# A change to a kernel

A Trainium2 kernel in raw Bass for eight cores. Each change is traced through the code before it is run; then its result is given, and at the end why.

## The inputs

From the reference program:

~~~python
kernel_name = 'mk_recurrent_d1_jaxref_2048_cb9241'
def setup_inputs(seed: int = 0):
    np.random.seed(seed)
    _w = jnp.asarray
    def _L0_attn_setup():
        import jax, jax.numpy as jnp
        import numpy as np
        B, L, DM, H, N = (4, 4096, 2048, 32, 128)
        HD = DM // H
        key = jax.random.key(seed)
        ks = jax.random.split(key, 6)
        x = jax.random.normal(ks[0], (B, L, DM), dtype=jnp.float32)
        Wx = jax.random.normal(ks[1], (DM, 2 * N + H), dtype=jnp.float32) * 0.02
        Wg = jax.random.normal(ks[2], (DM, DM), dtype=jnp.float32) * 0.02
        bg = jnp.zeros((DM,), dtype=jnp.float32)
        Wo = jax.random.normal(ks[3], (DM, DM), dtype=jnp.float32) * 0.02
        A = -1.0 + 0.1 * jax.random.normal(ks[4], (H, N), dtype=jnp.float32)
        Dp = jnp.ones((H,), dtype=jnp.float32)
        return {'x': x, 'Wx': Wx, 'Wg': Wg, 'bg': bg, 'Wo': Wo, 'A': A, 'Dp': Dp}
    _L0_attn_in = _L0_attn_setup()
    def _L0_ffn_setup():
        import jax, jax.numpy as jnp
        import numpy as np
        DIM = 2048
        INNER = 8192
        EPS_RMS = 1e-06
        EPS_Q = 1e-05
        def simple_rms_norm(x, dim):
            rms = jnp.sqrt(jnp.mean(x * x, axis=-1, keepdims=True) + EPS_RMS)
            return x / rms * dim ** (-0.5)
        def activation_quant(x):
            scale = 127.0 / jnp.clip(jnp.max(jnp.abs(x), axis=-1, keepdims=True), EPS_Q)
            return jnp.clip(jnp.round(x * scale), -128, 127) / scale
        def weight_quant(w):
            return jnp.sign(w) * jnp.mean(jnp.abs(w))
        def bit_linear(x, w, b, dim_in):
            x_norm = simple_rms_norm(x, dim_in)
            x_q = activation_quant(x_norm)
            w_q = weight_quant(w)
            return jnp.einsum('bsd,od->bso', x_q, w_q) + b
        key = jax.random.key(seed)
        k1, k2, k3, k4, k5 = jax.random.split(key, 5)
        bound1 = 1.0 / np.sqrt(DIM)
        bound2 = 1.0 / np.sqrt(INNER)
        return {'x': jax.random.normal(k1, (4, 2048, DIM), dtype=jnp.float32), 'w1': jax.random.uniform(k2, (INNER, DIM), jnp.float32, -bound1, bound1), 'b1': jax.random.uniform(k3, (INNER,), jnp.float32, -bound1, bound1), 'w2': jax.random.uniform(k4, (DIM, INNER), jnp.float32, -bound2, bound2), 'b2': jax.random.uniform(k5, (DIM,), jnp.float32, -bound2, bound2)}
    _L0_ffn_in = _L0_ffn_setup()
    _d = {
        "L0_attn_x": _L0_attn_in["x"],
        "L0_attn_Wx": _L0_attn_in["Wx"],
        "L0_attn_Wg": _L0_attn_in["Wg"],
        "L0_attn_bg": _L0_attn_in["bg"],
        "L0_attn_Wo": _L0_attn_in["Wo"],
        "L0_attn_A": _L0_attn_in["A"],
        "L0_attn_Dp": _L0_attn_in["Dp"],
        "L0_ffn_w1": _L0_ffn_in["w1"],
        "L0_ffn_b1": _L0_ffn_in["b1"],
        "L0_ffn_w2": _L0_ffn_in["w2"],
        "L0_ffn_b2": _L0_ffn_in["b2"],
    }
    _x0 = _d["L0_attn_x"]
    _d["L0_attn_x"] = jax.random.normal(jax.random.fold_in(jax.random.key(seed), 1), (4, 2048, 2048), dtype=_x0.dtype)
    del _x0
    return _d
~~~

## The kernel

This version passes the check below. Parts that the changes do not touch are left out, as marked.

~~~python
import numpy as np
import ml_dtypes
from contextlib import ExitStack
import concourse.bass as bass
import concourse.mybir as mybir
from concourse.bass_utils import run_bass_kernel_spmd
F32 = mybir.dt.float32
BF16 = mybir.dt.bfloat16
I32 = mybir.dt.int32
AF = mybir.ActivationFunctionType
ALU = mybir.AluOpType
AX = mybir.AxisListType
B_, T, D = 4, 2048, 2048
H, N, HD = 32, 128, 64
INNER = 8192
TOWN = 1024
NCORES = 8
SQD = float(np.sqrt(D))
MAGIC = 12582912.0
def build_program():
    nc = bass.Bass("TRN2", target_bir_lowering=False)
    def dram(name, shape, dt, kind="ExternalInput"):
        return nc.dram_tensor(name, shape, dt, kind=kind).ap()
# ... lines 24 to 33 left out
    w2_hbm = dram("w2blk", [64, 128, 2048], F32)
# ... lines 35 to 41 left out
    S2_hbm = dram("S2sc", [24, 128, 512], F32, "Internal")
    s_hbm = dram("ssc", [32, 128, 512], F32, "Internal")
    al2_hbm = dram("al2sc", [1, 128], F32, "Internal")
    EARLY = [[(0, 0)], [(0, 1)], [(1, 0), (1, 1), (0, 2)], [(1, 2), (0, 3), (1, 3)],
             [(2, 0), (2, 1), (0, 4), (1, 4)], [(2, 2), (2, 3), (0, 5), (1, 5)],
             [(2, 4), (2, 5), (0, 6), (1, 6)], [(2, 6), (0, 7), (1, 7), (2, 7)]]
    NE = sum(len(tile) for tile in EARLY)
    GROUPS = [g for tile in EARLY for g in tile] + [(ib, t) for ib in range(3, 16) for t in range(8)]
    BLOCK_END = [max(n for n, g in enumerate(GROUPS) if g[0] == ib) + 1 for ib in range(16)]
    def early_groups(L):
        first = sum(len(g) for g in EARLY[:L])
        return range(first, first + len(EARLY[L]))
    def sign_of(n):
        return 4 * (n // 8 + 1) + (n % 8) // 2 if n % 2 == 0 and n // 8 < 15 else None
    def resum_of(n):
        return (n - 65) // 4 if n >= 65 and n % 4 == 1 else None
    def own_turn(n):
        return n - 32 if 32 <= n < 40 else None
    def other_factors_of(n):
        if n in (32, 36):
            return 8 + (n - 32) // 4
        return 10 + (n - 44) // 2 if 44 <= n < 56 and n % 2 == 0 else None
    def other_turn(n):
        return 8 + (n - 41) // 2 if 41 <= n < 56 and n % 2 else None
    def turn_of(n):
        return own_turn(n) if own_turn(n) is not None else other_turn(n)
    def proj_step(n):
        return n - 56 if 56 <= n < 60 else None
    U0 = 61
    def unit_of(n):
        return n - U0 if U0 <= n < U0 + 64 else None
    def weigh_of(n):
        return (n - U0 - 4) // 2 if n >= U0 + 4 and (n - U0) % 2 == 0 else None
    def ysum_of(n):
        return (n - U0 - 6) // 2 if n >= U0 + 6 and (n - U0) % 2 == 0 else None
# ... lines 77 to 85 left out
    PLACE1 = {q: i for i, (q, sg, _) in enumerate(ORDER1) if sg}
    REPLACE1 = {q: i for i, (q, sg, _) in enumerate(ORDER1) if not sg}
    ORDER2 = []
    for q in range(64):
        ORDER2.append((q, True, q < 48))
        if 16 <= q < 48 and q % 2:
            ORDER2.append((48 + (q - 16) // 2, False, True))
    SIGNS2 = [sum(s for _, s, _ in ORDER2[:i + 1]) for i in range(len(ORDER2))]
    SUMS2 = [sum(a for _, _, a in ORDER2[:i + 1]) for i in range(len(ORDER2))]
    PLACE2 = {q: i for i, (q, sign, _) in enumerate(ORDER2) if sign}
    LAST_SUM = max(i for i in range(len(ORDER2)) if ORDER2[i][2])
    def sums_upto(q):
        return [i for i in range(PLACE2[q] + 1) if ORDER2[i][2]]
    def f2_tile_end(db, t):
        return 8 * (16 * db + 15) + t + 1 if db < 3 else 8 * 60 + 4 * (t + 1)
    with ExitStack() as ctx:
        base = nc.sbuf_base
        base = (base + 31) // 32 * 32
        def sb(name, at, cols, dt):
            return nc.alloc_sbuf_tensor_at(name, [128, cols], dt, offset=base + at)
        KB = 1024
# ... lines 107 to 114 left out
        a1col = sb("a1col", 1664, 24, F32)
        alphas = sb("alphas", 1760, 96, F32)
        aw1 = sb("aw1", 2176, 128, F32)
# ... lines 118 to 157 left out
        w2f = [sb(f"w2f{i}", (6 + 8 * i) * KB, 2048, F32) for i in range(3)]
        sg2 = [sb(f"sg2_{i}", at * KB, 2048, BF16) for i, at in enumerate((30, 34, 102, 106))]
        b2B = [sb(f"b2B{i}", (118 + 2 * i) * KB, 512, F32) for i in range(2)]
        al2B = sb("al2B", 3584, 128, F32)
        zb8 = [sb(f"zb8_{i}", (126 + 2 * i) * KB, 512, F32) for i in range(8)]
        zb = [sb(f"zb{i}", at * KB, 512, F32) for i, at in enumerate((110, 112, 114, 116, 122, 124))]
        sin = [sb(f"sin{i}", (126 + 2 * i) * KB, 512, F32) for i in range(4)]
        xin = [sb(f"xin{i}", (134 + 2 * i) * KB, 512, F32) for i in range(4)]
        sin8 = [sb(f"sin8_{i}", (6 + 2 * i) * KB, 512, F32) for i in range(8)]
        xin8 = [sb(f"xin8_{i}", (22 + 2 * i) * KB, 512, F32) for i in range(4)]
        pm = ctx.enter_context(nc.psum_tensor("pm", [128, 4096], F32))
        pmb = pm.bitcast(BF16)
        def S(name):
            return ctx.enter_context(nc.semaphore(name))
# ... lines 172 to 203 left out
        sgn2, abs2, f2_done = S("sgn2"), S("abs2"), S("f2_done")
        ev2_dve, ev2_act = S("ev2_dve"), S("ev2_act")
        S2_out = [S(f"S2_out{i}") for i in range(8)]
        al2_v, al2_out, al2_in = S("al2_dve"), S("al2_out"), S("al2_in")
        b2_in = [S(f"b2_in{i}") for i in range(2)]
        z_in = [S(f"z_in{i}") for i in range(6)]
        s_in = [S(f"s_in{i}") for i in range(4)]
        xf_in = [S(f"xf_in{i}") for i in range(4)]
        s8_in, x8_in = [S(f"s8_in{i}") for i in range(8)], [S(f"x8_in{i}") for i in range(8)]
        fz_done, si_done, ms_done, ax_done = S("fz_done"), S("si_done"), S("ms_done"), S("ax_done")
        o_out = [S(f"o_out{i}") for i in range(6)]
        block = ctx.enter_context(nc.Block())
        def bank(b):
            return pm[:, b * 512:(b + 1) * 512]
        def bank_bf(b):
            return pmb[:, b * 1024:(b + 1) * 1024]
        def w2_ready(i):
            first = PLACE2[48]
            if i < first:
                return w2_in[i % 3], 16 * (i // 3 + 1)
            return w2p_in[i % 3], 16 * ((i - first) // 3 + 1)
        def s_place(v):
            return sin[v % 4] if v < 24 else sin8[v - 24]
        def x_place(v):
            return xin[v % 4] if v < 24 else xin8[v - 24] if v < 28 else xin[v - 28]
        def s_ready(v):
            return (s_in[v % 4], 16 * (v // 4 + 1)) if v < 24 else (s8_in[v - 24], 16)
        def x_ready(v):
            return (xf_in[v % 4], 16 * (v // 4 + 1)) if v < 24 else (x8_in[v - 24], 16)
        def gate_banks(c):
            return pm[:, 3072:4096] if c % 2 else pm[:, 0:1024]
        def spread_banks(c):
            return pm[:, 2048:3072] if c % 2 else pm[:, 1024:2048]
        def sl_of(ib):
            return sl[ib] if ib < 4 else sl[ib % 2]
        def xl_ready(L):
            if L < 3:
                return xh_in[L], 16
            if L < 8:
                return xo_in[L % 3], 16 * (L // 3)
            return x_in[L % 2], 16 * ((L - 8) // 2 + 1)
        def x_tile(L):
            return xo[L % 3] if L < 8 else xt[L % 2]
        def normed_tile(L):
            return xno[L] if L < 8 else xnb[L % 2]
        def w1_ready(i):
            return w1_in[i % 3], 16 * (i // 3 + 1)
        def wo_of(t):
            return range((0, 10, 18, 25, 32)[min(t, 4)], (10, 18, 25, 32, 32)[min(t, 4)])
        def wo_bank(u):
            return bank((0, 1, 2, 3, 6, 7)[u % 6])
        def by_chunks(dst, i, half):
            return dst.rearrange("p (k t) -> p k t", k=16)[:, 8 * half:8 * half + 8, i * 128:(i + 1) * 128]
        def src_bank(b):
            return bank_bf(b).rearrange("p (k t) -> p k t", k=8)
        @block.sync
        def _(e):
# ... lines 261 to 282 left out
                        e.wait_ge(q2_done, 8 * (t - 1) + 2 * c + 2)
                    e.dma_start(out=row[:, c * 2048:(c + 1) * 2048].rearrange("p (b i) -> p b i", b=4),
                                in_=S1_hbm[t, 4 * c:4 * c + 4].rearrange("b p i -> p b i")).then_inc(row_in[c], 16)
            e.wait_ge(z_done, 32)
            def b2_load(db):
                e.dma_start(out=b2B[db % 2][:], in_=b2B_hbm[:, db * 512:(db + 1) * 512]).then_inc(b2_in[db % 2], 16)
            def final_loads(v):
                db, t = v // 8, v % 8
                if v in (8, 16):
                    e.wait_ge(fz_done, v)
                    b2_load(db + 1)
                if v == 0:
                    for i in range(8):
                        e.wait_ge(S2_out[i], 16 * 3)
                if db < 3:
                    if v >= 6:
                        e.wait_ge(o_out[v % 6], 16 * (v // 6))
                    e.dma_start(out=zb[v % 6][:], in_=S2_hbm[v]).then_inc(z_in[v % 6], 16)
                    if v >= 4:
                        e.wait_ge(ms_done, v - 3)
                elif v == 24:
                    e.wait_ge(sgn2, 64)
                e.dma_start(out=s_place(v)[:], in_=s_hbm[v]).then_inc(s_ready(v)[0], 16)
                if 4 <= v < 24:
                    e.wait_ge(ax_done, v - 3)
                if v == 28:
                    e.wait_ge(ax_done, 24)
                e.dma_start(out=x_place(v)[:],
                            in_=x_hbm[TOWN + t * 128:TOWN + (t + 1) * 128, db * 512:(db + 1) * 512]
                            ).then_inc(x_ready(v)[0], 16)
            def store_out(v):
                e.wait_ge(ax_done, v + 1)
                e.dma_start(out=out_hbm[(v % 8) * 128:(v % 8 + 1) * 128, (v // 8) * 512:(v // 8 + 1) * 512],
                            in_=zb[v % 6][:]).then_inc(o_out[v % 6], 16)
            for i in range(PLACE2[48]):
                if i >= 3:
                    e.wait_ge(sgn2, SIGNS2[i - 3])
                    e.wait_ge(abs2, SUMS2[i - 3])
                e.dma_start(out=w2f[i % 3][:], in_=w2_hbm[ORDER2[i][0]]).then_inc(w2_in[i % 3], 16)
                if i == 8:
                    e.wait_ge(q2_done, 64)
                    for j in range(3):
                        e.wait_ge(s_out[j], 16 * (11, 11, 10)[j])
                    b2_load(0)
                    b2_load(1)
            for v in range(32):
                final_loads(v)
                if v >= 3:
                    store_out(v - 3)
            for v in range(29, 32):
                store_out(v)
            for b in range(6):
                e.wait_ge(o_out[b], 16 * (6 if b < 2 else 5))
        @block.scalar
        def _(e):
            for dst, src in ((eyeb, eyeb_hbm), (At, At_hbm), (Dpc, Dpc_hbm), (bgc, bgc_hbm), (onehot, onehot_hbm)):
                e.dma_start(out=dst[:], in_=src).then_inc(const_in, 16)
            e.dma_start(out=maskc[:64], in_=maskc_hbm).then_inc(const_in, 16)
            def sign1(q):
                ib, i = q // 4, PLACE1[q]
                if q % 4 == 0 and ib >= 4:
                    e.wait_ge(f1_done, BLOCK_END[ib - 4 if ib < 6 else ib - 2])
                e.wait_ge(*w1_ready(i))
                e.activation(out=sl_of(ib)[:, (q % 4) * 2048:(q % 4 + 1) * 2048], in_=w1f[i % 3][:],
                             func=AF.Sign).then_inc(sgn1, 1)
            def resum(q):
                i = REPLACE1[q]
                e.wait_ge(*w1_ready(i))
                e.activation(out=w1f[i % 3][:], in_=w1f[i % 3][:], func=AF.Abs,
                             accum_out=aw1[:, q:q + 1]).then_inc(resum1, 1)
            def store1(n):
                ib, t = GROUPS[n]
                e.wait_ge((ev1_dve, ev1_act)[n % 2], n // 2 + 1)
                e.dma_start(out=S1_hbm[t, ib], in_=ev1[n % 4][:]).then_inc(s1_out[n % 4], 16)
            def evict1(n):
                if n % 2:
                    e.wait_ge(f1_done, n + 1)
                    if n >= 4:
                        e.wait_ge(s1_out[n % 4], 16 * (n // 4))
                    e.activation(out=ev1[n % 4][:], in_=bank(n % 4), func=AF.Copy).then_inc(ev1_act, 1)
                    store1(n - 1)
                    store1(n)
            def normed(L):
                o = 24 * (L % 2)
                e.wait_ge(nb_done, L + 1)
                if L >= 10:
                    e.wait_ge(tr_done, 2 * (L - 1))
                elif L >= 8:
                    e.wait_ge(v_done, 8)
                    e.wait_ge(xn_done, 8)
                e.activation(out=normed_tile(L)[:], in_=x_tile(L)[:], func=AF.Identity, scale=ls[:, o + 10:o + 11],
                             bias=ls[:, o + 12:o + 13]).then_inc(xn_done, 1)
            def evict_xn(L):
                if L == 0:
                    e.wait_ge(f1_done, max(BLOCK_END[2:4]))
                if L == 8:
                    e.wait_ge(tr_done, 16)
                e.wait_ge(tr_done, 2 * L + 1)
                e.activation(out=by_chunks(xnT_ow if L < 8 else xnT_ot, L % 8, 0), in_=src_bank(4),
                             func=AF.Copy).then_inc(evx_a, 1)
# ... lines 383 to 412 left out
            def unit(r):
                h, d, a = r // 2, d_t[r % 6], a_t[r % 3]
                e.wait_ge(dm_done, r + 1)
                e.activation(out=d[:], in_=d[:], func=AF.Ln, bias=1.0).then_inc(ln_done, 1)
                e.wait_ge(ln_done, r + 1)
                if r >= 3:
                    e.wait_ge(sc_done, r - 2)
                e.activation(out=a[:], in_=d[:], func=AF.Exp, scale=At[:, h:h + 1]).then_inc(ex_done, 1)
                e.wait_ge(ex_done, r + 1)
                e.activation(out=d[:], in_=d[:], func=AF.Square).then_inc(dd_done, 1)
            for n in range(NE, 128):
                L, p, r = other_factors_of(n), proj_step(n), unit_of(n)
# ... lines 425 to 439 left out
            for c in range(16):
                e.wait_ge(pg_done, c + 1)
                if c >= 1:
                    e.wait_ge(yf_done, c)
                e.activation(out=gt[:], in_=gate_banks(c), func=AF.Sigmoid, bias=bgc[:, c:c + 1]).then_inc(gt_done, 1)
            def wo_evict(u):
                e.wait_ge(wo_done, u + 1)
                if u >= 3:
                    e.wait_ge(s_out[u % 3], 16 * (u // 3))
                e.activation(out=sev[u % 3][:], in_=wo_bank(u), func=AF.Copy).then_inc(sev_done, 1)
                e.wait_ge(sev_done, u + 1)
                e.dma_start(out=s_hbm[u], in_=sev[u % 3][:]).then_inc(s_out[u % 3], 16)
            for t in range(8):
                us = list(wo_of(t))
                for c in range(4):
                    n = 4 * t + c
                    rc = row[:, c * 2048:(c + 1) * 2048]
                    e.wait_ge(z_done, n + 1)
                    e.activation(out=rc, in_=rc, func=AF.Gelu).then_inc(ge_done, 1)
                for c in range(4):
                    n = 4 * t + c
                    e.wait_ge(ge_done, n + 1)
                    if n >= 1:
                        e.wait_ge(sq2_done, n)
                    if c == 0 and t >= 1:
                        e.wait_ge(hst, 6 * t)
                    if c == 0 and t == 4:
                        e.wait_ge(wo_done, 32)
                    e.activation(out=k2T[t][:, 0:2048], in_=row[:, c * 2048:(c + 1) * 2048], func=AF.Square,
                                 accum_out=hs[:, c:c + 1]).then_inc(sq2_done, 1)
                if t == 7:
                    for q in range(2):
                        e.wait_ge(w2_in[q], 16)
                        e.activation(out=sg2[q][:], in_=w2f[q][:], func=AF.Sign).then_inc(sgn2, 1)
                for u in us:
                    wo_evict(u)
# ... lines 476 to 485 left out
                for p in range(8):
                    n = 8 * t + p
                    e.wait_ge(tp_done, n + 1)
                    e.activation(out=k2T[t][:, p * 1024:(p + 1) * 1024], in_=bank_bf(4 + n % 2), func=AF.Copy).then_inc(tev_done, 1)
            def silu(v):
                e.wait_ge(fz_done, v + 1)
                e.activation(out=zb[v % 6][:], in_=zb[v % 6][:], func=AF.Silu).then_inc(si_done, 1)
            for db in range(4):
                for q in range(16 * db + 3, min(64, 16 * db + 19)) if db else range(2, 19):
                    i = PLACE2[q]
                    e.wait_ge(*w2_ready(i))
                    if q < 4:
                        e.wait_ge(q2_done, 64)
                    else:
                        e.wait_ge(f2_done, 8 * (q - 3))
                    e.activation(out=sg2[q % 4][:], in_=w2f[i % 3][:], func=AF.Sign).then_inc(sgn2, 1)
                    if q >= 53:
                        for v in (2 * (q - 53), 2 * (q - 53) + 1):
                            silu(v)
                if db < 3:
                    for t in range(1, 8, 2):
                        v = 8 * db + t
                        e.wait_ge(f2_done, f2_tile_end(db, t))
                        if v >= 8:
                            e.wait_ge(S2_out[v % 8], 16 * (v // 8))
                        else:
                            for i in range(2):
                                e.wait_ge(s_out[i], 16 * 11)
                        e.activation(out=zb8[v % 8][:], in_=bank(t), func=AF.Copy).then_inc(ev2_act, 1)
            for v in range(22, 32):
                silu(v)
        @block.vector
        def _(e):
            ns = 0
            e.memset(onesf[:], 1.0).then_inc(ones_set, 1)
            def abs_sum1(q):
                i = PLACE1[q]
                e.wait_ge(*w1_ready(i))
                e.reduce_sum(out=aw1[:, q:q + 1], in_=w1f[i % 3][:], axis=AX.X, apply_absolute_value=True).then_inc(abs1, 1)
            def evict1(n):
                if n % 2 == 0:
                    e.wait_ge(f1_done, n + 1)
                    if n >= 4:
                        e.wait_ge(s1_out[n % 4], 16 * (n // 4))
                    e.tensor_copy(ev1[n % 4][:], bank(n % 4)).then_inc(ev1_dve, 1)
            def evict_xn(L):
                e.wait_ge(tr_done, 2 * L + 2)
                if L == 0:
                    e.wait_ge(f1_done, max(BLOCK_END[2:4]))
                e.tensor_copy(by_chunks(xnT_ow if L < 8 else xnT_ot, L % 8, 1), src_bank(5)).then_inc(evx_d, 1)
            def moments(L):
                o = 24 * (L % 2)
                e.wait_ge(*xl_ready(L))
                for j in range(4):
                    e.bn_stats(out=bnb[:, 6 * j:6 * j + 6], in_=x_tile(L)[:, j * 512:(j + 1) * 512]).then_inc(bn_done, 1)
                e.wait_ge(bn_done, 5 * L + 4)
                if L >= 2:
                    e.wait_ge(xn_done, L - 1)
                e.bn_aggr(out=ls[:, o + 4:o + 6], in_=bnb[:]).then_inc(bn_done, 1)
                e.wait_ge(bn_done, 5 * L + 5)
            for L in range(8):
                o = 24 * (L % 2)
                def c_(i, w=1):
                    return ls[:, o + i:o + i + w]
                def evict_early(halves):
                    ev = [n for n in early_groups(L - 1) if n % 2 == 0] if L else []
                    for n in ev[:1] if halves == 0 else ev[1:]:
                        evict1(n)
                moments(L)
                e.tensor_scalar(out=c_(7), in0=c_(5), scalar1=1e-5, scalar2=None, op0=ALU.add).then_inc(pin_done, 1)
                e.tensor_scalar(out=c_(8), in0=c_(5), scalar1=1.0 + 1e-6, scalar2=1e-11, op0=ALU.mult,
                                op1=ALU.add).then_inc(pin_done, 1)
                e.reduce_max(out=c_(2), in_=x_tile(L)[:], axis=AX.X).then_inc(mm_done, 1)
                e.wait_ge(pw_done, L + 1)
                e.scalar_tensor_tensor(out=c_(12), in0=c_(4), scalar=-1.0, in1=c_(10), op0=ALU.mult,
# ... lines 561 to 590 left out
            def other_factors(L):
                o = 24 * (L % 2)
                moments(L)
                e.tensor_scalar(out=ls[:, o + 7:o + 8], in0=ls[:, o + 5:o + 6], scalar1=1e-5, scalar2=None,
                                op0=ALU.add).then_inc(pin_done, 1)
            def other_bias(L):
                o = 24 * (L % 2)
                e.wait_ge(pw_done, L + 1)
                e.scalar_tensor_tensor(out=ls[:, o + 12:o + 13], in0=ls[:, o + 4:o + 5], scalar=-1.0,
                                       in1=ls[:, o + 10:o + 11], op0=ALU.mult, op1=ALU.mult).then_inc(nb_done, 1)
            def project(p):
                idx = (2, 3, 0, 1)[p]
                c0 = idx * 512
                e.wait_ge(e_set, p + 1)
                e.tensor_copy(ehl[:64, c0:c0 + 512], etmp[:64]).then_inc(hi_set, 1)
                e.wait_ge(hi_set, p + 1)
                e.tensor_sub(ehl[32:64, c0:c0 + 512], etmp[32:64], ehl[32:64, c0:c0 + 512]).then_inc(lo_set, 1)
                if idx >= 2:
                    e.wait_ge(pC_done, p + 1)
                    e.tensor_copy(Cfm[:, p * 512:(p + 1) * 512], bank(6)).then_inc(C_set, 1)
            def product(r):
                if r == 0:
                    e.wait_ge(eB_set, 4)
                    e.wait_ge(pE_done, 4)
                if r >= 6:
                    if r % 2:
                        e.wait_ge(py_done, (r - 5) // 2)
                    else:
                        e.wait_ge(sc_done, r - 4)
                half = r % 2
                e.wait_ge(pu_done, r + 1)
                e.tensor_mul(d_t[r % 6][:], eB[:, half * TOWN:(half + 1) * TOWN], pm[:, 2048:3072]).then_inc(dm_done, 1)
            def scan(r):
                d = d_t[r % 6]
                e.wait_ge(ex_done, r + 1)
                e.wait_ge(dd_done, r + 1)
                if r % 2:
                    e.wait_ge(sc_done, r)
                e.tensor_tensor_scan(out=d[:], data0=a_t[r % 3][:], data1=d[:],
                                     initial=d_t[(r - 1) % 6][:, TOWN - 1:TOWN] if r % 2 else 0.0,
                                     op0=ALU.mult, op1=ALU.add).then_inc(sc_done, 1)
            def weigh(h):
                e.wait_ge(sc_done, 2 * h + 2)
                if h == 0:
                    e.wait_ge(C_set, 2)
                d = d_t[(2 * h + 1) % 6]
                e.tensor_mul(d[:], d[:], Cfm[:]).then_inc(yp_done, 1)
# ... lines 638 to 658 left out
            e.wait_ge(resum1, 16)
            e.reduce_sum(out=alphas[:, 82:83], in_=aw1[:, 0:64], axis=AX.X).then_inc(al_v, 1)
            e.wait_ge(py_done, 32)
            e.tensor_copy(yhl[:64], pm[:64, 3072:4096]).then_inc(yhi_set, 1)
# ... lines 663 to 670 left out
                e.wait_ge(sf_done, c + 1)
                e.wait_ge(gt_done, c + 1)
                e.tensor_mul(yfB[:, c * TOWN:(c + 1) * TOWN], sf[:], gt[:]).then_inc(yf_done, 1)
            e.wait_ge(al_p, 1)
            e.tensor_scalar(out=a1col[:, 0:8], in0=qsm[:, 64:72], scalar1=bank(4)[:, 0:1],
                            scalar2=1.0 / (127.0 * INNER * D * SQD), op0=ALU.mult, op1=ALU.mult).then_inc(al_v, 1)
            e.wait_ge(al_v, 2)
            e.wait_ge(b1_in, 16)
            for t in range(8):
# ... lines 680 to 684 left out
                for c in range(4):
                    e.wait_ge(ge_done, 4 * t + c + 1)
                    e.reduce_max(out=hs[:, 4 + c:5 + c], in_=row[:, c * 2048:(c + 1) * 2048], axis=AX.X,
                                 apply_absolute_value=True).then_inc(mx_done, 1)
                e.wait_ge(mx_done, 4 * t + 4)
                e.reduce_max(out=hs[:, 8:9], in_=hs[:, 4:8], axis=AX.X).then_inc(hst, 1)
                e.wait_ge(sq2_done, 4 * t + 4)
                e.reduce_sum(out=hs[:, 9:10], in_=hs[:, 0:4], axis=AX.X).then_inc(hst, 1)
                e.wait_ge(hst, 6 * t + 2)
                e.tensor_scalar(out=hs[:, 11:12], in0=hs[:, 9:10], scalar1=1.0, scalar2=1e-6 * INNER,
                                op0=ALU.mult, op1=ALU.add).then_inc(hst, 1)
                e.wait_ge(pw2_done, t + 1)
                e.tensor_scalar(out=a1col[:, 8 + t:9 + t], in0=hs[:, 8:9], scalar1=hs[:, 10:11], scalar2=1e-5,
                                op0=ALU.mult, op1=ALU.max).then_inc(hst, 1)
                e.wait_ge(hst, 6 * t + 4)
                e.reciprocal(out=hs[:, 12:13], in_=a1col[:, 8 + t:9 + t]).then_inc(hst, 1)
                e.wait_ge(hst, 6 * t + 5)
                e.tensor_scalar(out=hs[:, 13:14], in0=hs[:, 12:13], scalar1=127.0, scalar2=hs[:, 10:11],
# ... lines 703 to 715 left out
                            e.wait_ge(tp_done, n - 1)
                        e.tensor_scalar(out=k2c[p][:], in0=row[:, (2 * c + p) * 1024:(2 * c + p + 1) * 1024],
                                        scalar1=MAGIC, scalar2=None, op0=ALU.subtract).then_inc(q2_done, 1)
            done = 0
            for db in range(3):
                for i in sums_upto(16 * db + 18)[done:]:
                    q = ORDER2[i][0]
                    e.wait_ge(*w2_ready(i))
                    e.reduce_sum(out=aw1[:, 64 + q:65 + q], in_=w2f[i % 3][:], axis=AX.X,
                                 apply_absolute_value=True).then_inc(abs2, 1)
                    done += 1
                if db == 2:
                    e.wait_ge(abs2, 64)
                    e.reduce_sum(out=alphas[:, 81:82], in_=aw1[:, 64:128], axis=AX.X).then_inc(al2_v, 1)
                for t in range(0, 8, 2):
                    v = 8 * db + t
                    e.wait_ge(f2_done, f2_tile_end(db, t))
                    if v >= 8:
                        e.wait_ge(S2_out[v % 8], 16 * (v // 8))
                    else:
                        for i in range(2):
                            e.wait_ge(s_out[i], 16 * 11)
                    e.tensor_copy(zb8[v % 8][:], bank(t)).then_inc(ev2_dve, 1)
            e.wait_ge(al2_in, 16)
            e.reduce_sum(out=alphas[:, 83:84], in_=al2B[:], axis=AX.X).then_inc(al2_v, 1)
            e.wait_ge(al2_v, 2)
            e.tensor_scalar(out=a1col[:, 16:24], in0=a1col[:, 8:16], scalar1=alphas[:, 83:84],
                            scalar2=1.0 / (127.0 * INNER * D), op0=ALU.mult, op1=ALU.mult).then_inc(al2_v, 1)
            e.wait_ge(al2_v, 3)
            def times_s(v):
                e.wait_ge(si_done, v + 1)
                e.wait_ge(*s_ready(v))
                e.tensor_mul(zb[v % 6][:], zb[v % 6][:], s_place(v)[:]).then_inc(ms_done, 1)
            def plus_x(v):
                e.wait_ge(ms_done, v + 1)
                e.wait_ge(*x_ready(v))
                e.tensor_add(zb[v % 6][:], zb[v % 6][:], x_place(v)[:]).then_inc(ax_done, 1)
            for v in range(32):
                db, t = v // 8, v % 8
                e.wait_ge(b2_in[db % 2], 16 * (db // 2 + 1))
                if db < 3:
                    e.wait_ge(z_in[v % 6], 16 * (v // 6 + 1))
                    src = zb[v % 6][:]
                else:
                    e.wait_ge(f2_done, f2_tile_end(3, t))
                    e.wait_ge(o_out[v % 6], 16 * (v // 6))
                    src = bank(t)
                e.scalar_tensor_tensor(out=zb[v % 6][:], in0=src, scalar=a1col[:, 16 + t:17 + t],
                                       in1=b2B[db % 2][:], op0=ALU.mult, op1=ALU.add).then_inc(fz_done, 1)
                if v >= 1:
                    times_s(v - 1)
                if v >= 2:
                    plus_x(v - 2)
            times_s(31)
            plus_x(30)
            plus_x(31)
        @block.tensor
        def _(e):
            def group1(n):
                ib, t = GROUPS[n]
                if n >= 4:
                    e.wait_ge((ev1_dve, ev1_act)[n % 2], n // 2 - 1)
                if n < 32:
                    e.wait_ge(evk, 2 * (t + 1))
                for k in range(16):
                    if k % 4 == 0 and (n < NE or t == 0):
                        e.wait_ge(sgn1, 4 * ib + k // 4 + 1)
                    m = e.matmul(bank(n % 4), k1T[:, k * TOWN + t * 128:k * TOWN + (t + 1) * 128],
                                 sl_of(ib)[:, k * 512:(k + 1) * 512], start=(k == 0), stop=(k == 15))
                m.then_inc(f1_done, 1)
            def turn(L):
                e.wait_ge(xn_done, L + 1)
                for half in range(2):
                    if L >= 1:
                        e.wait_ge((evx_a, evx_d)[half], L)
                    for k in range(8 * half, 8 * half + 8):
                        m = e.transpose(bank_bf(4 + half)[:, (k % 8) * 128:(k % 8 + 1) * 128],
                                        normed_tile(L)[:, k * 128:(k + 1) * 128], eyeb[:])
                    m.then_inc(tr_done, 1)
# ... lines 795 to 829 left out
            def spread(r):
                h, half = r // 2, r % 2
                if r == 0:
                    e.wait_ge(lo_set, 4)
                    e.wait_ge(sel_in, 32)
                else:
                    e.wait_ge(dm_done, r)
                for tc in range(2):
                    m = e.matmul(bank(4 + tc), bsel[:64, h * 128:(h + 1) * 128],
                                 ehl[:64, half * TOWN + tc * 512:half * TOWN + (tc + 1) * 512], start=True, stop=True)
                m.then_inc(pu_done, 1)
            def y_sum(h):
                if h == 0:
                    e.wait_ge(eB_set, 4)
                    e.wait_ge(e_set, 4)
                e.wait_ge(yp_done, h + 1)
                for tc in range(2):
                    m = e.matmul(bank(6 + tc)[:64], onehot[:, 31 - h:95 - h],
                                 d_t[(2 * h + 1) % 6][:, tc * 512:(tc + 1) * 512], start=(h == 0), stop=(h == H - 1))
                m.then_inc(py_done, 1)
# ... lines 850 to 920 left out
            def group2(q, t):
                db, g = q // 16, q % 16
                if q == 0:
                    e.wait_ge(tev_done, 64)
                    e.wait_ge(sev_done, 32)
                elif g == 0:
                    e.wait_ge((ev2_dve, ev2_act)[t % 2], 4 * (db - 1) + t // 2 + 1)
                for c in range(4):
                    ic = 4 * g + c
                    m = e.matmul(bank(t), k2T[t][:, ic * 128:(ic + 1) * 128], sg2[q % 4][:, c * 512:(c + 1) * 512],
                                 start=(ic == 0), stop=(ic == 63))
                m.then_inc(f2_done, 1)
# ... lines 933 to 941 left out
        def _(e):
            def x_load(L):
                r0 = TOWN + L * 128 if L < 8 else (L - 8) * 128
                e.dma_start(out=x_tile(L)[:], in_=x_hbm[r0:r0 + 128, :]).then_inc(xl_ready(L)[0], 16)
# ... lines 946 to 972 left out
            def wg_load(c):
                e.dma_start(out=WgB[c % 3][:], in_=Wg_hbm[c]).then_inc(wg_in[c % 3], 16)
# ... lines 975 to 979 left out
            def wo_load(db):
                if db >= 2:
                    e.wait_ge(wo_done, 8 * (db - 1))
                e.dma_start(out=WoB[db % 2].rearrange("p (k c) -> p k c", k=16),
                            in_=Wo_hbm[:, db * 512:(db + 1) * 512].rearrange("(k p) c -> p k c", p=128)
                            ).then_inc(wo_in[db % 2], 16)
# ... lines 986 to 995 left out
            for t in range(8):
# ... lines 997 to 1000 left out
                if t == 0:
                    wo_load(3)
            def spill(db):
                for t in range(8):
                    v = 8 * db + t
                    e.wait_ge((ev2_dve, ev2_act)[t % 2], 4 * db + t // 2 + 1)
                    e.dma_start(out=S2_hbm[v], in_=zb8[v % 8][:]).then_inc(S2_out[v % 8], 16)
            def w2_load(i):
                e.wait_ge(sgn2, SIGNS2[i - 3])
                e.wait_ge(abs2, SUMS2[i - 3])
                e.dma_start(out=w2f[i % 3][:], in_=w2_hbm[ORDER2[i][0]]).then_inc(w2p_in[i % 3], 16)
            spill(0)
            spill(1)
            for q in range(48, 51):
                w2_load(PLACE2[q])
            e.wait_ge(al2_v, 1)
            e.dma_start(out=al2_hbm.rearrange("o p -> p o"), in_=alphas[:, 81:82]).then_inc(al2_out, 16)
            e.wait_ge(al2_out, 16)
            e.dma_start(out=al2B[:], in_=al2_hbm.broadcast_to([128, 128])).then_inc(al2_in, 16)
            spill(2)
            for q in range(51, 64):
                w2_load(PLACE2[q])
    return nc
def host_inputs(full):
# ... lines 1025 to 1032 left out
    A = np.asarray(full["L0_attn_A"], np.float32)
# ... lines 1034 to 1074 left out
def assemble(results):
    out = np.empty((B_, T, D), np.float32)
    for c in range(NCORES):
        b, gg = c // 2, c % 2
        out[b, gg * TOWN:(gg + 1) * TOWN, :] = results[c]["out"]
    return out
def kernel(**inputs):
    in_maps = host_inputs(inputs)
    nc = build_program()
    res = run_bass_kernel_spmd(nc, in_maps, core_ids=list(range(NCORES)))
    return assemble(res.results)
~~~

## The check

Each version is built for the chip and then run in the instruction-level simulator with its race detector on. The run must end, and the outputs must be finite and agree with the reference within bounds. A version can fail by a data race, a semaphore race, a deadlock, NaN or inf, wrong values, a read of memory that it has not written, or a refusal by the build. The simulator fills memory that was never written with NaN and refuses most reads of bytes that still belong to an earlier tile. The race detector takes semaphore waits and drains, with what follows from them, as order. Queue order serves between TensorE's matmuls and transposes, except in the row-tile case below; on another engine it does not order a compute instruction's write after an earlier compute instruction's read, whatever the distance. It also counts as data races, when nothing orders them, two engines on one PSUM bank and 32-partition quadrant, reads included; two matmuls from different row tiles of one tiling mode into one bank and quadrant; and two Pool instructions in which different Q7 cores both read or both write the same 16 partitions, the cores being counted from each operand's start partition. A wait on an engine's compute instruction covers its earlier compute instructions. Most reads of SBUF or PSUM bytes last written under another tensor's name are refused, padding included.

## Change 1, to the kernel above

~~~diff
--- before.py
+++ after.py
@@ -86,14 +86,14 @@
     PLACE1 = {q: i for i, (q, sg, _) in enumerate(ORDER1) if sg}
     REPLACE1 = {q: i for i, (q, sg, _) in enumerate(ORDER1) if not sg}
     ORDER2 = []
-    for q in range(64):
-        ORDER2.append((q, True, q < 48))
-        if 16 <= q < 48 and q % 2:
-            ORDER2.append((48 + (q - 16) // 2, False, True))
+    for q in range(32):
+        ORDER2.append((q, True, True))
+        if q % 2:
+            ORDER2.append((32 + q // 2, False, True))
+    ORDER2 += [(q, True, False) for q in range(32, 64)]
     SIGNS2 = [sum(s for _, s, _ in ORDER2[:i + 1]) for i in range(len(ORDER2))]
     SUMS2 = [sum(a for _, _, a in ORDER2[:i + 1]) for i in range(len(ORDER2))]
     PLACE2 = {q: i for i, (q, sign, _) in enumerate(ORDER2) if sign}
-    LAST_SUM = max(i for i in range(len(ORDER2)) if ORDER2[i][2])
     def sums_upto(q):
         return [i for i in range(PLACE2[q] + 1) if ORDER2[i][2]]
     def f2_tile_end(db, t):
@@ -160,9 +160,10 @@
         b2B = [sb(f"b2B{i}", (118 + 2 * i) * KB, 512, F32) for i in range(2)]
         al2B = sb("al2B", 3584, 128, F32)
         zb8 = [sb(f"zb8_{i}", (126 + 2 * i) * KB, 512, F32) for i in range(8)]
-        zb = [sb(f"zb{i}", at * KB, 512, F32) for i, at in enumerate((110, 112, 114, 116, 122, 124))]
-        sin = [sb(f"sin{i}", (126 + 2 * i) * KB, 512, F32) for i in range(4)]
-        xin = [sb(f"xin{i}", (134 + 2 * i) * KB, 512, F32) for i in range(4)]
+        w2e = [sb(f"w2e{i}", (38 + 8 * i) * KB, 2048, F32) for i in range(3)]
+        zb = [sb(f"zb{i}", at * KB, 512, F32) for i, at in enumerate((110, 112, 114))]
+        sin = [sb(f"sin{i}", at * KB, 512, F32) for i, at in enumerate((116, 122))]
+        xin = [sb(f"xin{i}", at * KB, 512, F32) for i, at in enumerate((124, 4))]
         sin8 = [sb(f"sin8_{i}", (6 + 2 * i) * KB, 512, F32) for i in range(8)]
         xin8 = [sb(f"xin8_{i}", (22 + 2 * i) * KB, 512, F32) for i in range(4)]
         pm = ctx.enter_context(nc.psum_tensor("pm", [128, 4096], F32))
@@ -206,30 +207,34 @@
         S2_out = [S(f"S2_out{i}") for i in range(8)]
         al2_v, al2_out, al2_in = S("al2_dve"), S("al2_out"), S("al2_in")
         b2_in = [S(f"b2_in{i}") for i in range(2)]
-        z_in = [S(f"z_in{i}") for i in range(6)]
-        s_in = [S(f"s_in{i}") for i in range(4)]
-        xf_in = [S(f"xf_in{i}") for i in range(4)]
+        z_in = [S(f"z_in{i}") for i in range(3)]
+        s_in = [S(f"s_in{i}") for i in range(2)]
+        xf_in = [S(f"xf_in{i}") for i in range(2)]
         s8_in, x8_in = [S(f"s8_in{i}") for i in range(8)], [S(f"x8_in{i}") for i in range(8)]
         fz_done, si_done, ms_done, ax_done = S("fz_done"), S("si_done"), S("ms_done"), S("ax_done")
-        o_out = [S(f"o_out{i}") for i in range(6)]
+        o_out = [S(f"o_out{i}") for i in range(3)]
+        o8_out = S("o8_out")
+        w2e_in, abs2e = [S(f"w2e_in{i}") for i in range(3)], S("abs2e")
         block = ctx.enter_context(nc.Block())
         def bank(b):
             return pm[:, b * 512:(b + 1) * 512]
         def bank_bf(b):
             return pmb[:, b * 1024:(b + 1) * 1024]
         def w2_ready(i):
-            first = PLACE2[48]
+            first = PLACE2[32]
             if i < first:
                 return w2_in[i % 3], 16 * (i // 3 + 1)
             return w2p_in[i % 3], 16 * ((i - first) // 3 + 1)
+        def z_place(v):
+            return zb[v % 3] if v < 24 else zb8[v - 24]
         def s_place(v):
-            return sin[v % 4] if v < 24 else sin8[v - 24]
+            return sin[v % 2] if v < 24 else sin8[v - 24]
         def x_place(v):
-            return xin[v % 4] if v < 24 else xin8[v - 24] if v < 28 else xin[v - 28]
+            return xin[v % 2] if v < 24 else xin8[v - 24] if v < 28 else (xin + sin)[v - 28]
         def s_ready(v):
-            return (s_in[v % 4], 16 * (v // 4 + 1)) if v < 24 else (s8_in[v - 24], 16)
+            return (s_in[v % 2], 16 * (v // 2 + 1)) if v < 24 else (s8_in[v - 24], 16)
         def x_ready(v):
-            return (xf_in[v % 4], 16 * (v // 4 + 1)) if v < 24 else (x8_in[v - 24], 16)
+            return (xf_in[v % 2], 16 * (v // 2 + 1)) if v < 24 else (x8_in[v - 24], 16)
         def gate_banks(c):
             return pm[:, 3072:4096] if c % 2 else pm[:, 0:1024]
         def spread_banks(c):
@@ -283,6 +288,11 @@
                         e.wait_ge(q2_done, 8 * (t - 1) + 2 * c + 2)
                     e.dma_start(out=row[:, c * 2048:(c + 1) * 2048].rearrange("p (b i) -> p b i", b=4),
                                 in_=S1_hbm[t, 4 * c:4 * c + 4].rearrange("b p i -> p b i")).then_inc(row_in[c], 16)
+                if t == 0:
+                    for j in range(16):
+                        if j >= 3:
+                            e.wait_ge(abs2e, j - 2)
+                        e.dma_start(out=w2e[j % 3][:], in_=w2_hbm[48 + j]).then_inc(w2e_in[j % 3], 16)
             e.wait_ge(z_done, 32)
             def b2_load(db):
                 e.dma_start(out=b2B[db % 2][:], in_=b2B_hbm[:, db * 512:(db + 1) * 512]).then_inc(b2_in[db % 2], 16)
@@ -291,20 +301,18 @@
                 if v in (8, 16):
                     e.wait_ge(fz_done, v)
                     b2_load(db + 1)
-                if v == 0:
-                    for i in range(8):
-                        e.wait_ge(S2_out[i], 16 * 3)
                 if db < 3:
-                    if v >= 6:
-                        e.wait_ge(o_out[v % 6], 16 * (v // 6))
-                    e.dma_start(out=zb[v % 6][:], in_=S2_hbm[v]).then_inc(z_in[v % 6], 16)
-                    if v >= 4:
-                        e.wait_ge(ms_done, v - 3)
+                    e.wait_ge(S2_out[v % 8], 16 * (db + 1))
+                    if v >= 3:
+                        e.wait_ge(o_out[v % 3], 16 * (v // 3))
+                    e.dma_start(out=zb[v % 3][:], in_=S2_hbm[v]).then_inc(z_in[v % 3], 16)
+                    if v >= 2:
+                        e.wait_ge(ms_done, v - 1)
                 elif v == 24:
                     e.wait_ge(sgn2, 64)
                 e.dma_start(out=s_place(v)[:], in_=s_hbm[v]).then_inc(s_ready(v)[0], 16)
-                if 4 <= v < 24:
-                    e.wait_ge(ax_done, v - 3)
+                if 2 <= v < 24:
+                    e.wait_ge(ax_done, v - 1)
                 if v == 28:
                     e.wait_ge(ax_done, 24)
                 e.dma_start(out=x_place(v)[:],
@@ -313,8 +321,8 @@
             def store_out(v):
                 e.wait_ge(ax_done, v + 1)
                 e.dma_start(out=out_hbm[(v % 8) * 128:(v % 8 + 1) * 128, (v // 8) * 512:(v // 8 + 1) * 512],
-                            in_=zb[v % 6][:]).then_inc(o_out[v % 6], 16)
-            for i in range(PLACE2[48]):
+                            in_=z_place(v)[:]).then_inc(o_out[v % 3] if v < 24 else o8_out, 16)
+            for i in range(PLACE2[32]):
                 if i >= 3:
                     e.wait_ge(sgn2, SIGNS2[i - 3])
                     e.wait_ge(abs2, SUMS2[i - 3])
@@ -325,14 +333,19 @@
                         e.wait_ge(s_out[j], 16 * (11, 11, 10)[j])
                     b2_load(0)
                     b2_load(1)
-            for v in range(32):
+            for v in range(24):
                 final_loads(v)
-                if v >= 3:
-                    store_out(v - 3)
-            for v in range(29, 32):
+                if v >= 2:
+                    store_out(v - 2)
+            store_out(22)
+            store_out(23)
+            for v in range(24, 32):
+                final_loads(v)
+            for v in range(24, 32):
                 store_out(v)
-            for b in range(6):
-                e.wait_ge(o_out[b], 16 * (6 if b < 2 else 5))
+            for b in range(3):
+                e.wait_ge(o_out[b], 16 * 8)
+            e.wait_ge(o8_out, 16 * 8)
         @block.scalar
         def _(e):
             for dst, src in ((eyeb, eyeb_hbm), (At, At_hbm), (Dpc, Dpc_hbm), (bgc, bgc_hbm), (onehot, onehot_hbm)):
@@ -461,6 +474,8 @@
                     e.wait_ge(ge_done, n + 1)
                     if n >= 1:
                         e.wait_ge(sq2_done, n)
+                    if c == 0 and t == 0:
+                        e.wait_ge(abs2e, 16)
                     if c == 0 and t >= 1:
                         e.wait_ge(hst, 6 * t)
                     if c == 0 and t == 4:
@@ -489,7 +504,7 @@
                     e.activation(out=k2T[t][:, p * 1024:(p + 1) * 1024], in_=bank_bf(4 + n % 2), func=AF.Copy).then_inc(tev_done, 1)
             def silu(v):
                 e.wait_ge(fz_done, v + 1)
-                e.activation(out=zb[v % 6][:], in_=zb[v % 6][:], func=AF.Silu).then_inc(si_done, 1)
+                e.activation(out=z_place(v)[:], in_=z_place(v)[:], func=AF.Silu).then_inc(si_done, 1)
             for db in range(4):
                 for q in range(16 * db + 3, min(64, 16 * db + 19)) if db else range(2, 19):
                     i = PLACE2[q]
@@ -499,9 +514,8 @@
                     else:
                         e.wait_ge(f2_done, 8 * (q - 3))
                     e.activation(out=sg2[q % 4][:], in_=w2f[i % 3][:], func=AF.Sign).then_inc(sgn2, 1)
-                    if q >= 53:
-                        for v in (2 * (q - 53), 2 * (q - 53) + 1):
-                            silu(v)
+                    if 36 <= q < 60:
+                        silu(q - 36)
                 if db < 3:
                     for t in range(1, 8, 2):
                         v = 8 * db + t
@@ -512,7 +526,7 @@
                             for i in range(2):
                                 e.wait_ge(s_out[i], 16 * 11)
                         e.activation(out=zb8[v % 8][:], in_=bank(t), func=AF.Copy).then_inc(ev2_act, 1)
-            for v in range(22, 32):
+            for v in range(24, 32):
                 silu(v)
         @block.vector
         def _(e):
@@ -671,6 +685,9 @@
                 e.wait_ge(sf_done, c + 1)
                 e.wait_ge(gt_done, c + 1)
                 e.tensor_mul(yfB[:, c * TOWN:(c + 1) * TOWN], sf[:], gt[:]).then_inc(yf_done, 1)
+                e.wait_ge(w2e_in[c % 3], 16 * (c // 3 + 1))
+                e.reduce_sum(out=aw1[:, 112 + c:113 + c], in_=w2e[c % 3][:], axis=AX.X,
+                             apply_absolute_value=True).then_inc(abs2e, 1)
             e.wait_ge(al_p, 1)
             e.tensor_scalar(out=a1col[:, 0:8], in0=qsm[:, 64:72], scalar1=bank(4)[:, 0:1],
                             scalar2=1.0 / (127.0 * INNER * D * SQD), op0=ALU.mult, op1=ALU.mult).then_inc(al_v, 1)
@@ -716,17 +733,7 @@
                             e.wait_ge(tp_done, n - 1)
                         e.tensor_scalar(out=k2c[p][:], in0=row[:, (2 * c + p) * 1024:(2 * c + p + 1) * 1024],
                                         scalar1=MAGIC, scalar2=None, op0=ALU.subtract).then_inc(q2_done, 1)
-            done = 0
-            for db in range(3):
-                for i in sums_upto(16 * db + 18)[done:]:
-                    q = ORDER2[i][0]
-                    e.wait_ge(*w2_ready(i))
-                    e.reduce_sum(out=aw1[:, 64 + q:65 + q], in_=w2f[i % 3][:], axis=AX.X,
-                                 apply_absolute_value=True).then_inc(abs2, 1)
-                    done += 1
-                if db == 2:
-                    e.wait_ge(abs2, 64)
-                    e.reduce_sum(out=alphas[:, 81:82], in_=aw1[:, 64:128], axis=AX.X).then_inc(al2_v, 1)
+            def spill(db):
                 for t in range(0, 8, 2):
                     v = 8 * db + t
                     e.wait_ge(f2_done, f2_tile_end(db, t))
@@ -736,6 +743,21 @@
                         for i in range(2):
                             e.wait_ge(s_out[i], 16 * 11)
                     e.tensor_copy(zb8[v % 8][:], bank(t)).then_inc(ev2_dve, 1)
+            def abs_sum2(i):
+                q = ORDER2[i][0]
+                e.wait_ge(*w2_ready(i))
+                e.reduce_sum(out=aw1[:, 64 + q:65 + q], in_=w2f[i % 3][:], axis=AX.X,
+                             apply_absolute_value=True).then_inc(abs2, 1)
+            first = len(sums_upto(18))
+            for i in sums_upto(18):
+                abs_sum2(i)
+            spill(0)
+            for i in sums_upto(32)[first:]:
+                abs_sum2(i)
+            e.wait_ge(abs2, 48)
+            e.wait_ge(abs2e, 16)
+            e.reduce_sum(out=alphas[:, 81:82], in_=aw1[:, 64:128], axis=AX.X).then_inc(al2_v, 1)
+            spill(1)
             e.wait_ge(al2_in, 16)
             e.reduce_sum(out=alphas[:, 83:84], in_=al2B[:], axis=AX.X).then_inc(al2_v, 1)
             e.wait_ge(al2_v, 2)
@@ -745,30 +767,33 @@
             def times_s(v):
                 e.wait_ge(si_done, v + 1)
                 e.wait_ge(*s_ready(v))
-                e.tensor_mul(zb[v % 6][:], zb[v % 6][:], s_place(v)[:]).then_inc(ms_done, 1)
+                e.tensor_mul(z_place(v)[:], z_place(v)[:], s_place(v)[:]).then_inc(ms_done, 1)
             def plus_x(v):
                 e.wait_ge(ms_done, v + 1)
                 e.wait_ge(*x_ready(v))
-                e.tensor_add(zb[v % 6][:], zb[v % 6][:], x_place(v)[:]).then_inc(ax_done, 1)
+                e.tensor_add(z_place(v)[:], z_place(v)[:], x_place(v)[:]).then_inc(ax_done, 1)
             for v in range(32):
                 db, t = v // 8, v % 8
+                if v == 15:
+                    spill(2)
                 e.wait_ge(b2_in[db % 2], 16 * (db // 2 + 1))
                 if db < 3:
-                    e.wait_ge(z_in[v % 6], 16 * (v // 6 + 1))
-                    src = zb[v % 6][:]
+                    e.wait_ge(z_in[v % 3], 16 * (v // 3 + 1))
+                    src = zb[v % 3][:]
                 else:
                     e.wait_ge(f2_done, f2_tile_end(3, t))
-                    e.wait_ge(o_out[v % 6], 16 * (v // 6))
+                    e.wait_ge(S2_out[t], 16 * 3)
                     src = bank(t)
-                e.scalar_tensor_tensor(out=zb[v % 6][:], in0=src, scalar=a1col[:, 16 + t:17 + t],
+                e.scalar_tensor_tensor(out=z_place(v)[:], in0=src, scalar=a1col[:, 16 + t:17 + t],
                                        in1=b2B[db % 2][:], op0=ALU.mult, op1=ALU.add).then_inc(fz_done, 1)
-                if v >= 1:
+                if v % 24 >= 1:
                     times_s(v - 1)
-                if v >= 2:
+                if v % 24 >= 2:
                     plus_x(v - 2)
-            times_s(31)
-            plus_x(30)
-            plus_x(31)
+                if v in (23, 31):
+                    times_s(v)
+                    plus_x(v - 1)
+                    plus_x(v)
         @block.tensor
         def _(e):
             def group1(n):
@@ -1010,13 +1035,15 @@
                 e.wait_ge(abs2, SUMS2[i - 3])
                 e.dma_start(out=w2f[i % 3][:], in_=w2_hbm[ORDER2[i][0]]).then_inc(w2p_in[i % 3], 16)
             spill(0)
-            spill(1)
-            for q in range(48, 51):
+            for q in range(32, 35):
                 w2_load(PLACE2[q])
             e.wait_ge(al2_v, 1)
             e.dma_start(out=al2_hbm.rearrange("o p -> p o"), in_=alphas[:, 81:82]).then_inc(al2_out, 16)
             e.wait_ge(al2_out, 16)
             e.dma_start(out=al2B[:], in_=al2_hbm.broadcast_to([128, 128])).then_inc(al2_in, 16)
+            spill(1)
+            for q in range(35, 51):
+                w2_load(PLACE2[q])
             spill(2)
             for q in range(51, 64):
                 w2_load(PLACE2[q])
~~~

### Trace

1. The diff in order.
   - `ORDER2`: w2 blocks 32–47 get a sum-only pass between 0–31; 32–63 are then loaded for signs only. `LAST_SUM` is removed.
   - Buffers: `w2e` (three of 8 KiB at 38 KB); `zb` cut to three, `sin` and `xin` to two each; `xin[1]` at 4 KB.
   - Semaphores: smaller `z_in`, `s_in`, `xf_in`, `o_out`; new `o8_out`, `w2e_in`, `abs2e`.
   - `w2_ready` and the place helpers; the last eight results live in `zb8`.
   - Sync: 16 `w2e` loads after row tile 0; new final loads and stores.
   - Scalar: a wait `abs2e` 16; silu moved to q = 36..59, then 24..31.
   - Vector: 16 sums in the gate loop; al2 sum after `spill(0)`; `spill(2)` at v == 15.
   - Pool queue: al2 exchange moved before `spill(1)`; `w2_load` ranges changed.

2. `ORDER2` by hand: places 0, 1, 2 are q 0, q 1, q 32 (sum only); q 2 is place 3; q 18 is 18+9 = 27; q 31 is 46; place 47 is q 47 sum only; q 32 for sign is place 48. Scalar's early `for q in range(2)` uses `w2f[0]` and `w2f[1]`, which are still q 0 and q 1. `w2_ready(48)` gives `w2p_in[0]`, 16, and 50 gives `w2p_in[2]`, 16, one load per slot. `SUMS2[47]` is 48, matching `e.wait_ge(abs2, 48)`. `sums_upto(18)` holds 28 entries, and `sums_upto(32)` holds 48 because entry 48 has no sum. Columns 64–111 come from these and 112–127 from `aw1[:, 112 + c:113 + c]`, fed by `w2_hbm[48 + j]`. Every column is written once, and both waits precede the sum over `aw1[:, 64:128]`.

3. Can slot reuse of `w2f` run ahead? Load i waits for signs and sums through i-3. Place 5 needs sgn2 2 and abs2 3, so the sum-only place 2 is read before slot 2 is overwritten. The Pool queue applies the same waits at 48 and on. Reuse is ordered.

4. `w2e`: load j ≥ 3 waits `abs2e` j-2, so j = 3 waits for sum 0 and j = 15 for sum 12. Vector's c = 15 waits `w2e_in[0]` at 96, the sixth load of slot 0. Does sync block the gate loop? Row tile 0 loads are issued before these, and the printed gate waits (`sf_done`, `gt_done`) come from other engines, with Wg on the Pool queue. Scalar's `abs2e` 16 wait follows its own gate loop, and vector reaches 16 in that loop. No cycle shows.

5. Who else holds 38–62 KB? The later writer is guarded: scalar waits `abs2e` 16 before its first Square into `k2T[0]`, and later `k2T` tiles follow in its stream. For earlier tenants, the allocations (lines 118–157) and the waits ahead of row tile 0 (lines 261–282) are left out. Whether a gate-phase operand lies there cannot be read, so this stays open.

6. Vector and scalar around al2. Vector: 28 sums, `spill(0)`, 20 sums, al2 sum, `spill(1)`, wait `al2_in`. Pool queue: `spill(0)`, loads of q 32–34, wait `al2_v` 1, exchange, `spill(1)`, loads 35–50, `spill(2)`, loads 51–63. Scalar's db = 1 signs run q 19..34, whose last three blocks are issued before the exchange; it then evicts odd banks of db 1, so the Pool queue's `spill(1)` completes and q 35 loads. Place 50 waits for sign q 31 and sum 48, both reachable. No loop.

7. Is `spill(2)` at v == 15 placed to hang? Scalar's db = 2 loop ends at q = 50 with `silu(14)`, needing `fz_done` 15, which v = 14 gives before the spill. Vector at v = 14 runs `times_s(13)`, whose silu is at q = 49 and needs f2_done 8·46 only. Then both evict db 2 (vector even, scalar odd), tensor enters q 48, the Pool queue spills and loads q 51. `silu(15)` at q = 51 needs v = 15, after the spill. At v = 23, `times_s(23)` needs q = 59, whose sign needs f2_done 448. One fewer unit before the spill would have left `silu(14)` waiting, but 15 matches exactly.

8. Sync against vector in the ring of three. Trip v = 2: zb[2] load, `ms_done` 1 (from vector v = 1), s load, `ax_done` 1 (vector v = 2, whose first operand is already issued), x load, store 0. Trip v = 3: zb[0] waits `o_out[0]` 16, issued in trip 2. Trip 16: `fz_done` 16, S2_out[0] 48, then `o_out[1]` 80 for five stores (1, 4, 7, 10, 13); store 13 was issued in trip 15. Trip 23: `o_out[2]` 112, seven stores. End: eight per slot, 128. Each z_in, s_in and xf_in slot has its earlier consumer finished before the next load, so no two loads share a pending count.

9. Early start of the final loads: `v` now waits only `S2_out[v % 8]` at 16·(db+1). Does anything still use 110–126 KB? Sync itself waited q2_done 64 and all s_out before, and S2_out follows f2_done, hence `tev_done` 64 and `sev_done` 32. `xin[1]` at 4–6 KB lies between `al2B` (3584+512 = 4096) and `w2f0` at 6 KB; its previous tenant is on left-out lines, but transpose and s users are closed by the same chain. S2 counts rise to 32 only after db 1 evictions waited for 16, so a wait at 16 has one meaning.

10. Last eight: `zb8[t]` is rewritten after `S2_out[t]` 48, which covers scalar's copy too. Vector reads bank(t) after `f2_tile_end(3, t)` (484 for t = 0), when tensor is on other banks. Sync waits sgn2 64 before `sin8` and `xin8` cover `w2f`. `x_place(30)` is `sin[0]`, after `ax_done` 24, past `times_s(22)`. Vector skips `times_s` at v = 24, having closed 23, and ends with 31. `o8_out` is waited for only at its total of 128. New operands are SBUF or PSUM fp32 on ScalarE or VectorE, and the in-place ops chain through `fz_done`, `si_done`, `ms_done`, so the Trainium skill's warning that VectorE's drain does not secure a read after a write is met.

11. Weighing: no printed line fails. The riskiest access is the early `w2e` load into 38–62 KB; `e.wait_ge(abs2e, 16)` closes its later side, and the earlier side rests on unseen lines, where a data race would be the failure. The tight scheduling at v == 15 closes. The forecast is a pass.

Verdict before the run: it passes the check (chance of passing: 75 in 100).

### Result

The version passed the check. It also gave the right result on a Trainium2 chip.

## Why change 1 passed

A near version deadlocked:

~~~text
DeadlockException: Deadlock detected!
simulate(): machine quiescent with 5 timeline(s) still parked — deadlock:
  Core 0: DVE waits for SP, SP waits for DVE.
  Core 0: DVE is stuck at I-5025 (EventSemaphore, just before kernel.py:770): s8_in0 (Sem223) is 0 and must be >= 16. SP I-892 (DMACopy, kernel.py:313) would add 16, but comes 3 instructions after I-889, where SP is stuck.
  Core 0: SP is stuck at I-889 (EventSemaphore, just before kernel.py:323): ax_done (Sem242) is 23 and must be >= 24. DVE I-5029 (TensorTensor, kernel.py:774) would add 1, but comes 4 instructions after I-5025, where DVE is stuck; 8 more instructions would add to it.
[cut]
~~~

From that version to this one:

~~~diff
--- before.py
+++ after.py
@@ -787,11 +787,12 @@
                 e.scalar_tensor_tensor(out=z_place(v)[:], in0=src, scalar=a1col[:, 16 + t:17 + t],
                                        in1=b2B[db % 2][:], op0=ALU.mult, op1=ALU.add).then_inc(fz_done, 1)
-                if v >= 1:
+                if v % 24 >= 1:
                     times_s(v - 1)
-                if v >= 2:
+                if v % 24 >= 2:
                     plus_x(v - 2)
-            times_s(31)
-            plus_x(30)
-            plus_x(31)
+                if v in (23, 31):
+                    times_s(v)
+                    plus_x(v - 1)
+                    plus_x(v)
         @block.tensor
         def _(e):
~~~

The place where the near version broke is the hand-over from the ring of three to the last eight results. Sync issues `store_out(23)`, which waits for `ax_done` 24, before any `final_loads(v)` with v from 24. So vector must issue `plus_x(23)` before anything that needs `s8_in`.

The passing code does this: at v = 23 the branch `if v in (23, 31):` runs `times_s(23)`, `plus_x(22)` and `plus_x(23)`, and `if v % 24 >= 1:` with `if v % 24 >= 2:` stops v = 24 and v = 25 from repeating them.

In the near version `plus_x(23)` came only at v = 25, behind `times_s(24)`. Its message shows that cycle. DVE is stuck at I-5025 for `s8_in0` 16. SP I-892, which would add it, comes 3 instructions after I-889, where SP waits for `ax_done` 24 and sees 23. DVE I-5029, which would give the missing one, comes 4 instructions after I-5025. The "8 more" are the additions for results 24 to 31.

The rule comes from the code and the message: each queue issues in order, so an instruction behind a blocked wait cannot release the other queue. The passing version ran in the simulator and on a chip; the near version on a chip is not run.

The trace in hindsight. Step 10 decided it, but only in passing: "Vector skips `times_s` at v = 24, having closed 23". It never set this against sync's `store_out(23)` standing before `final_loads(24)`, so the cycle the line prevents was not traced, and step 11 ranked the `w2e` loads as the riskiest.

False, step 7: "needs f2_done 8·46 only". The sign of q = 49 also waits on `w2_ready`, and `silu(13)` waits for `fz_done` 14. Step 7 also makes the place too tight with "15 matches exactly": by the printed lines `spill(2)` on vector waits for `f2_done` 383 at most and for no eviction by scalar, and the sign of q = 47 stands before `silu(14)` in scalar's queue, so with the spill at v == 14 vector would still go on to give `fz_done` 15.

Step 5 rested on left-out lines for the earlier tenants of 38 to 62 KB, and step 9 for the earlier tenant of 4 KB; the pass settles both for the simulator's detector. The other recounted numbers agree: 28 and 48 sums, 96, 448, 80, 112, 128 and 484.

To carry over. When a software-pipelined loop changes buffers partway and the loading queue drains its stores before the new loads, check that the compute queue finishes the old tail before its first wait on those loads.
